# A change to a kernel

A Trainium2 kernel in raw Bass. Each change is traced through the code before it is run; then its result is given, and at the end why.

## The inputs

From the reference program:

~~~python
kernel_name = 'mk_xattn_ffn_d4_seqx_r8_65de11'
~~~

The reference program's inputs, by name, type and shape:

~~~text
x: float32 [2, 256, 512]
ctx_4096: float32 [2, 512, 512]
mask_1x1xSxS2_ff0: float32 [1, 1, 256, 512]
L0_xattn_x1_scale: float32 [1]
L0_xattn_x1_zp: float32 [1]
L0_xattn_x2_scale: float32 [1]
L0_xattn_x2_zp: float32 [1]
L0_ffn_qweight: int32 [8, 512, 16]
L0_ffn_lut4: float32 [512, 16]
L0_ffn_lut8: float32 [512, 256]
L0_ffn_bias: float32 [512]
L1_xattn_Wq_d: float32 [512, 64]
L1_xattn_W_qk: float32 [64, 512]
L1_xattn_Wkv_d: float32 [512, 32]
L1_xattn_Wv_u: float32 [32, 512]
L1_ffn_w_gate: float32 [1376, 512]
L1_ffn_w_up: float32 [1376, 512]
L1_ffn_w_down: float32 [512, 1376]
L1_ffn_s_gate: float32 [1]
L1_ffn_s_up: float32 [1]
L1_ffn_s_down: float32 [1]
L2_xattn_q_proj_w: float32 [4096, 512]
L2_xattn_k_proj_w: float32 [1024, 512]
L2_xattn_v_proj_w: float32 [1024, 512]
L2_xattn_o_proj_w: float32 [512, 4096]
L2_xattn_q_norm_w: float32 [128]
L2_xattn_k_norm_w: float32 [128]
L2_ffn_router_weight: float32 [64, 512]
L2_ffn_router_bias: float32 [64]
L2_ffn_expert_bias: float32 [64, 512]
L3_xattn_conv_w: float32 [1, 2, 7]
L3_xattn_bn_gamma: float32 [1]
L3_xattn_bn_beta: float32 [1]
L3_ffn_Wb: float32 [512, 512]
L3_ffn_bias: float32 [512]
L3_ffn_Wr: float32 [8, 512]
L3_ffn_A: float32 [8, 16, 512]
L3_ffn_Bm: float32 [8, 512, 16]
~~~

## The kernel

This version passes the check below. Parts that the changes do not touch are left out, as marked.

~~~python
from contextlib import ExitStack
import numpy as np
import concourse.bass as bass
from concourse import mybir
F32, BF16, I32, F32R = mybir.dt.float32, mybir.dt.bfloat16, mybir.dt.int32, mybir.dt.float32r
ALU = mybir.AluOpType
ACT = mybir.ActivationFunctionType
AX = mybir.AxisListType
P = 128
B, SEQ, D = 2, 256, 512
CTX = 512
TILES = B * SEQ // P
TPB = SEQ // P
KT = D // P
CTILES = B * CTX // P
# ... lines 16 to 18 left out
BANKS = 8
class Own:
    def __init__(self, engine, semaphore):
        self.engine, self.semaphore, self.count = engine, semaphore, 0
# ... lines 23 to 25 left out
    def wait(self):
        self.engine.wait_ge(self.semaphore, self.count)
class Core:
    def __init__(self, nc, stack):
        self.nc, self.stack, self.norms, self.turned, self.label = nc, stack, 0, 0, ""
        self.used, self.stale = [], []
        sb = self.sbuf
        self.x = sb("x", [P, TILES, D], F32)
        self.xn = sb("xn", [P, TILES, D], F32)
        self.xnT = sb("xnT", [P, KT, TILES * P], F32)
        self.ctxT = sb("ctxT", [P, KT, B * CTX], F32)
        self.ident = sb("ident", [P, P], F32)
# ... lines 38 to 45 left out
        self.bank = [stack.enter_context(nc.psum_tensor(f"bank{i}", [P, 512], F32)) for i in range(BANKS)]
        self.vown = Own(nc.vector, self.keep("vector_own"))
        self.pown = Own(nc.gpsimd, self.keep("gpsimd_own"))
        self.aown = Own(nc.scalar, self.keep("scalar_own"))
# ... lines 50 to 71 left out
    def keep(self, name):
        return self.stack.enter_context(self.nc.semaphore(name))
# ... lines 74 to 76 left out
def after(step, steps=1):
# ... lines 78 to 82 left out
        self.engine, self.semaphore, self.i, self.per, self.base, self.count = engine, semaphore, i, per, base, 0
# ... lines 84 to 86 left out
    def wait(self):
        value = self.base + self.count
        self.engine.wait_ge(self.semaphore, value if self.i is None else self.i * self.per + value)
class StepOwn:
    def __init__(self, engine, semaphore, step, per):
        self.engine, self.semaphore, self.step, self.per, self.count = engine, semaphore, step, per, 0
# ... lines 93 to 95 left out
    def wait(self):
        self.engine.wait_ge(self.semaphore, at(self.step, self.per, self.count))
# ... lines 98 to 109 left out
def norm_rows(k, n):
    v = k.nc.vector
    v.wait_ge(k.rstd_ready, n + 1)
    for t in range(TILES):
        v.tensor_scalar(k.xn[:, t, :], k.x[:, t, :], k.meanvar[:, t, 0:1], k.rstd[:, t:t + 1],
                        ALU.subtract, ALU.mult).then_inc(k.xn_ready, 1)
# ... lines 116 to 134 left out
def tile_norms_vector(k, n, ready=None):
    v, own = k.nc.vector, k.vown
# ... lines 137 to 149 left out
    def rows(t):
        v.wait_ge(k.tile_rstd, TILES * n + t + 1)
        v.tensor_scalar(k.xn[:, t, :], k.x[:, t, :], k.meanvar[:, t, 0:1], k.rstd[:, t:t + 1],
                        ALU.subtract, ALU.mult).then_inc(k.tile_xn, 1)
# ... lines 154 to 170 left out
    v, own = k.nc.vector, k.vown
# ... lines 172 to 176 left out
def tile_rows_vector(k, n, t):
    v = k.nc.vector
    v.wait_ge(k.tile_rstd, TILES * n + t + 1)
    v.tensor_scalar(k.xn[:, t, :], k.x[:, t, :], k.meanvar[:, t, 0:1], k.rstd[:, t:t + 1],
                    ALU.subtract, ALU.mult).then_inc(k.tile_xn, 1)
# ... lines 182 to 199 left out
        sb = lambda name, shape, dtype: k.sbuf("tw_" + name, shape, dtype, stack)
# ... lines 201 to 254 left out
def ternary_totals_tensor(k, bank):
    tw, pe = k.ternary, k.nc.tensor
    pe.wait_ge(tw.summed, len(tw.PIECES))
    pe.matmul(bank[:, 0:len(tw.PIECES)], k.ones[:, :], tw.total[:, :], start=True, stop=True).then_inc(tw.total_psum, 1)
# ... lines 259 to 263 left out
        last = k.vown(v.tensor_reduce(tw.sums[:, w:w + 1], bank[:, tw.FIRST_OF[w]:tw.FIRST_OF[w + 1]], AX.X, ALU.add))
# ... lines 265 to 311 left out
def layer0(k, dram):
# ... lines 313 to 321 left out
    with ExitStack() as s:
# ... lines 323 to 352 left out
        S_ = {x: k.sem(f"l0_{x}") for x in names}
        WT, C, X, Y, KEYS = k.bank[0:2], k.bank[2:4], k.bank[2:4], k.bank[4:8], (k.bank[1], k.bank[0])
        weight_bank = lambda o: (k.bank[0], k.bank[2], k.bank[3], k.bank[2])[o]
        with nc.Block(no_gpsimd_drain=True) as block:
# ... lines 357 to 370 left out
            def _(g):
# ... lines 372 to 374 left out
                g.memset(k.ident[:, :], 0.0).then_inc(S_["identity_zeroed"], 1)
# ... lines 376 to 411 left out
            def _(v):
# ... lines 413 to 451 left out
                v.tensor_tensor(diff[:, :, :], lut[:, :, 1::2], lut[:, :, 0::2], ALU.subtract).then_inc(S_["diff_ready"], 1)
# ... lines 453 to 466 left out
                for t in range(TILES):
                    v.wait_ge(S_["x_rectified"], t + 1)
                    v.tensor_scalar(k.xn[:, t, :], k.xn[:, t, :], 255.0, ROUND, ALU.min, ALU.add).then_inc(S_["x_rounded"], 1)
# ... lines 470 to 492 left out
                def update(t):
                    v.wait_ge(S_["ffn_psum"], t + 1)
                    v.tensor_tensor(k.x[:, t, :], Y[t][:, :], k.x[:, t, :], ALU.add).then_inc(S_["x_done"], 1)
                    v.wait_ge(S_["x_done"], t + 1)
# ... lines 497 to 500 left out
            def _(a):
# ... lines 502 to 558 left out
                a.copy(lw.wv[:, :], lw.raw_v[:, :]).then_inc(lw.wv_high, 1)
                for b in range(B):
                    a.wait_ge(lw.keys_psum, b + 1)
                    a.copy(lw.keysT[:, b, :], KEYS[b][:, :]).then_inc(lw.keys_high, 1)
# ... lines 563 to 568 left out
            def _(pe):
# ... lines 570 to 579 left out
                def columns(b):
# ... lines 581 to 659 left out
        self.high, self.low = k.keep("context_high"), k.keep("context_low")
def context_split(k):
    c, g = k.context, k.nc.gpsimd
    for f in range(KT):
        g.tensor_copy(c.parts[:, 0, f, :], k.ctxT[:, f, :]).then_inc(c.high, 1)
        g.wait_ge(c.high, f + 1)
        g.tensor_tensor(c.parts[:, 1, f, :], k.ctxT[:, f, :], c.parts[:, 0, f, :], ALU.subtract).then_inc(c.low, 1)
class LatentWeights:
    def __init__(self, k, stack):
        sb = lambda name, shape, dtype: k.sbuf("l1_" + name, shape, dtype, stack)
# ... lines 670 to 685 left out
def latent_weights_split(k):
# ... lines 687 to 690 left out
    g.tensor_tensor(lw.wqk[:, 1, :], lw.raw_qk[:, :], lw.wqk[:, 0, :], ALU.subtract).then_inc(lw.wqk_low, 1)
def layer1_attention(k, dram):
# ... lines 693 to 706 left out
    with ExitStack() as s:
# ... lines 708 to 718 left out
        k.flags = k.xn[:, 3, :].bitcast(BF16).rearrange("p (j c) -> p j c", j=2)
# ... lines 720 to 723 left out
        S_ = {x: k.sem(f"l1a_{x}") for x in names}
        S, T, O, Q, X = k.bank[0:3], k.bank[3:5], k.bank[5], k.bank[6], k.bank[7]
# ... lines 726 to 735 left out
        with nc.Block(no_gpsimd_drain=True) as block:
# ... lines 737 to 748 left out
            def _(pe):
# ... lines 750 to 775 left out
                def turn(u):
                    if u >= 2:
                        pe.wait_ge(S_["probsT_ready"], u - 1)
                    pe.wait_ge(S_["probs_ready"], u + 1)
                    for c in range(CPB):
                        last = pe.transpose(T[u % 2][:, c * P:(c + 1) * P], probs[:, u % 4, c * P:(c + 1) * P],
                                            k.ident[:, :])
                    last.then_inc(S_["probsT_psum"], 1)
# ... lines 784 to 946 left out
            def _(a):
# ... lines 948 to 958 left out
                def copy_turned(u):
# ... lines 960 to 964 left out
                    a.copy(probsT[:, u % 8, :, :], T[u % 2][:, :].rearrange("p (c q) -> p c q", c=CPB))\
                     .then_inc(S_["probsT_ready"], 1)
                def copy_mixed(t):
# ... lines 968 to 970 left out
                    a.copy(mixedT[:, :], O[:, :]).then_inc(S_["mixedT_ready"], 1)
# ... lines 972 to 993 left out
def layer1_ffn(k, dram):
# ... lines 995 to 997 left out
    I, IT, TAIL, wscale = INNER, IT1, TAIL1, tw.wscale
# ... lines 999 to 1001 left out
    with ExitStack() as s:
# ... lines 1003 to 1027 left out
        half = lambda h: slice(h * TPB, (h + 1) * TPB)
        G, U, T, O = k.bank[0:2], k.bank[2:4], k.bank[4:6], k.bank[6:8]
        with nc.Block(no_gpsimd_drain=True) as block:
# ... lines 1031 to 1048 left out
            def _(a):
                def x4T_copy(t):
                    a.wait_ge(x4T_psum, t + 1)
                    a.copy(x4T[:, :, t * P:(t + 1) * P],
                           T[t % 2][:, 0:256].bitcast(BF16).rearrange("p (f c) -> p f c", f=KT)).then_inc(x4T_ready, 1)
                for t in range(TILES):
                    a.wait_ge(k.tile_xn, TILES * n + t + 1)
                    a.activation(t1[:, t, :], k.xn[:, t, :], ACT.Abs, accum_out=beta[:, t:t + 1]).then_inc(beta_ready, 1)
                x4T_copy(0)
                x4T_copy(1)
                def x8T_copy(t):
                    for half, (first, last) in enumerate(((0, 8), (8, IT))):
                        a.wait_ge(x8T_psum, 2 * t + half + 1)
                        rows = P if half == 0 else TAIL
                        source = T[half][:, :].bitcast(BF16).rearrange("p (f c) -> p f c", f=8)
                        if half == 0:
                            a.copy(x8T[:, 0:8, t * P:(t + 1) * P], source).then_inc(x8T_ready, 1)
                        else:
                            k.aown(a.copy(x8T[:, 8:IT - 1, t * P:(t + 1) * P], source[:, 0:IT - 9, :]))
                            a.copy(x8T[0:TAIL, IT - 1, t * P:(t + 1) * P], source[0:TAIL, IT - 9, :])\
# ... lines 1069 to 1088 left out
            def _(v):
                own = k.vown
                tile_variance_vector(k, TILES - 1)
                def quantise4(h):
# ... lines 1093 to 1100 left out
                    for t in tiles:
                        own(v.tensor_scalar(t1[:, t, :], k.xn[:, t, :], SQRT7, binv[:, t:t + 1], ALU.mult, ALU.mult))
                    own.wait()
                    for t in tiles:
                        own(v.tensor_scalar(t1[:, t, :], t1[:, t, :], ROUND, ROUND, ALU.add, ALU.subtract))
# ... lines 1106 to 1137 left out
                def rounded(t):
                    own(v.tensor_scalar(inner[:, t % 2, :], inner[:, t % 2, :], ROUND, ROUND, ALU.add, ALU.subtract))
# ... lines 1140 to 1176 left out
            def _(pe):
                def turn4(t):
# ... lines 1179 to 1181 left out
                    for f in range(KT):
                        last = pe.transpose(T[t % 2][:, 0:256].bitcast(BF16)[:, f * P:(f + 1) * P],
# ... lines 1184 to 1187 left out
                def turn8(t):
                    pe.wait_ge(x8_ready, t + 1)
                    for f in range(IT):
# ... lines 1191 to 1194 left out
                        last = pe.transpose(T[half][:, :].bitcast(BF16)[0:rows, f % 8 * P:(f % 8 + 1) * P],
# ... lines 1196 to 1198 left out
                def gate_up(t):
                    pe.wait_ge(x4T_ready, t + 1)
                    for c, (c0, c1) in enumerate(CHUNKS):
# ... lines 1202 to 1207 left out
                        for w, bank, ready in ((GATE, G, gate_psum), (UP, U, up_psum)):
                            for f in range(KT):
                                last = pe.matmul(bank[i % 2][:, 0:c1 - c0], x4T[:, f, t * P:(t + 1) * P],
# ... lines 1211 to 1243 left out
        sb = lambda name, shape, dtype: k.sbuf("l2_" + name, shape, dtype, stack)
# ... lines 1245 to 1258 left out
def first_group_split(k):
# ... lines 1260 to 1263 left out
    for f in range(0, KT, 2):
        last = g.tensor_tensor(gw.wkv[:, 1, f:f + 2], gw.raw_kv[:, f:f + 2, :], gw.wkv[:, 0, f:f + 2], ALU.subtract)
# ... lines 1266 to 1269 left out
    for f in range(KT):
        last = g.tensor_tensor(gw.wq[:, 1, f], gw.raw_q[:, f, :], gw.wq[:, 0, f], ALU.subtract)
    last.then_inc(gw.q_low, 1)
def layer2_attention(k, dram):
    nc, n, gw = k.nc, k.tile_norms - 1, k.group_weights
    HEADS, GROUPS, HD, REP, GW = 32, GROUPS2, HD2, REP2, GW2
    STEPS = GROUPS * B
    UNITS = REP * TPB
    PAIRS = REP
    CHUNKS = 1 + TPB
    KV = CPB // 2
    COPIES = KV + TPB
# ... lines 1282 to 1294 stand in the diff
        wo = k.sbuf("wo2", [P, 2, REP, D], F32R, s)
        raw_o = gw.raw_q
        rows = k.xn
        k.flags = k.xn[:, 3, :].bitcast(BF16).rearrange("p (j c) -> p j c", j=2)
        masked = k.xnT[:, 0:2, :]
        spread = k.xnT[:, 2:4, :].rearrange("p f c -> p (f c)")
# ... lines 1301 to 1305 left out
        keysT = k.sbuf("keysT2", [P, 2, B * CTX], F32R, s)
        values = k.sbuf("values2", [P, 2, CTILES, HD], F32R, s)
        mask = k.sbuf("mask", [P, TPB, CTX], F32, s)
        weights = k.sbuf("norm_weights", [P, 2], F32, s)
        keyscale = weights
        probs = k.sbuf("probs2", [P, 3, CTX], F32, s)
# ... lines 1312 to 1320 left out
        S_ = {x: k.sem(f"l2a_{x}") for x in names}
        S, T, V, R, J = k.bank[0:2], k.bank[2:4], k.bank[4], k.bank[5], k.bank[6:8]
# ... lines 1323 to 1331 left out
        def turned(step, c):
            b, source = batch(step), R[:, :]
            if c == KEYS:
                return [keysT[:, part, b * CTX:(b + 1) * CTX] for part in range(2)], source
            return ([queriesT[:, part, :, c * P:(c + 1) * P] for part in range(2)],
                    source.rearrange("p (h q) -> p h q", h=REP))
        with nc.Block(no_gpsimd_drain=True) as block:
            @block.sync
            def _(sp):
# ... lines 1341 to 1368 left out
                with sp.Fori(0, STEPS // 2 - 1) as i:
                    run((i, 1))
                    run((i, 2))
                run((None, STEPS - 1), last=True)
# ... lines 1373 to 1376 left out
            def _(g):
                k.clear_stale()
                def kv_weights_low(step):
                    g.wait_ge(gw.kv_high, group(step) + 2)
                    g.tensor_tensor(wkv[:, 1], gw.raw_kv[:, :, :], wkv[:, 0], ALU.subtract).then_inc(gw.kv_low, 1)
                def q_weights_low(step):
                    g.wait_ge(gw.q_high, group(step) + 2)
                    g.tensor_tensor(wq[:, 1], gw.raw_q[:, :, :], wq[:, 0], ALU.subtract).then_inc(gw.q_low, 1)
                def o_weights_low(step, half):
                    heads = slice(half * REP // 2, (half + 1) * REP // 2)
                    if half == 0:
                        g.wait_ge(S_["o_high"], group(step) + 1)
                    g.tensor_tensor(wo[:, 1, heads], raw_o[:, heads], wo[:, 0, heads], ALU.subtract)\
# ... lines 1390 to 1400 left out
                def scale_heads(step, j):
                    heads = slice(2 * j, 2 * j + 2)
# ... lines 1403 to 1413 left out
                    g.tensor_tensor(headsT[:, 1, heads, :], mixed[:, heads, :], headsT[:, 0, heads, :], ALU.subtract)\
# ... lines 1415 to 1442 left out
                with g.Fori(0, STEPS // 2 - 1) as i:
                    run((i, 1))
                    run((i, 2))
                run((None, STEPS - 1), last=True)
                for j in range(2):
                    scale_heads((None, STEPS - 1), j)
            @block.tensor
            def _(pe):
# ... lines 1451 to 1472 left out
                def project_q(step, t, half):
# ... lines 1474 to 1478 left out
                    last = product((S if is_start(step) else J)[t][:, :],
                                   [[xnT2[:, a, f, token:token + P] for a in range(2)] for f in range(KT)],
# ... lines 1481 to 1497 left out
                def turn_rows(step, c):
# ... lines 1499 to 1502 left out
                    for h in range(REP):
                        last = pe.transpose(R[:, h * P:(h + 1) * P], rows[:, c, h * P:(h + 1) * P], k.ident[:, :])
                    last.then_inc(S_["rowsT_psum"], 1)
                def scores(step, u):
# ... lines 1507 to 1513 left out
                    product(S[u % 2][:, :], [[queriesT[:, a, h, token:token + P] for a in range(2)]],
                            [[keysT[:, x, b * CTX:(b + 1) * CTX] for x in range(2)]]).then_inc(S_["scores_psum"], 1)
                def turn_probs(step, u):
# ... lines 1517 to 1519 left out
                    for c in range(CPB):
                        last = pe.transpose(T[u % 2][:, c * P:(c + 1) * P], probs[:, u % 3, c * P:(c + 1) * P],
                                            k.ident[:, :])
# ... lines 1523 to 1576 left out
                start, final = (None, 0), (None, STEPS - 1)
                def turn_x(t):
# ... lines 1579 to 1581 left out
                    for f in range(KT):
                        last = pe.transpose(T[t % 2][:, f * P:(f + 1) * P], k.xn[:, t, f * P:(f + 1) * P], k.ident[:, :])
# ... lines 1584 to 1587 left out
                pe.wait_ge(k.context.low, KT)
# ... lines 1589 to 1606 left out
                with pe.Fori(0, STEPS // 2 - 1) as i:
# ... lines 1608 to 1615 left out
            def _(a):
# ... lines 1617 to 1619 left out
                def copy_kv(step, j):
                    a.wait_ge(S_["kv_psum"], at(step, KV, j + 1))
                    both = J[j][:, :].rearrange("p (r c) -> p r c", r=2)
                    a.copy(rows[:, KEYS, j * 2 * HD:(j + 1) * 2 * HD].rearrange("p (r c) -> p r c", r=2), both[:, :, 0:HD])
# ... lines 1624 to 1631 left out
                    a.copy(values[:, 0, r:r + 2, :], both[:, :, HD:2 * HD]).then_inc(S_["values_high"], 1)
                def copy_q(step, t):
                    source = (S if is_start(step) else J)[t]
                    a.wait_ge(S_["q_psum"], at(step, TPB, t + 1))
                    a.copy(rows[:, t, :], source[:, :])
# ... lines 1637 to 1640 left out
                def rowsT_high(step, c):
                    a.wait_ge(S_["rowsT_psum"], at(step, CHUNKS, TURNS.index(c) + 1))
                    (high, _), source = turned(step, c)
                    if c == KEYS:
                        a.activation(high, source, ACT.Copy, scale=keyscale[:, 0:1]).then_inc(S_["rowsT_high"], 1)
                    else:
                        a.copy(high, source).then_inc(S_["rowsT_high"], 1)
# ... lines 1648 to 1655 left out
                def probsT_high(step, u):
# ... lines 1657 to 1660 left out
                    a.copy(probsT[:, 0, p % 2, :, u % 2 * P:(u % 2 + 1) * P],
                           T[u % 2][:, :].rearrange("p (c q) -> p c q", c=CPB)).then_inc(S_["probsT_high"], 1)
                def copy_mixed(step, p):
                    a.wait_ge(S_["mix_psum"], at(step, PAIRS, p + 1))
                    a.wait_ge(S_["heads_low"], headed(after(step, -1), p // 2 + 1))
                    a.copy(mixed[:, p, :], V[:, 0:SEQ]).then_inc(S_["mix_copied"], 1)
                def kv_weights_high(group):
                    a.wait_ge(gw.kv_loaded, 16 * group + 16)
                    a.copy(wkv[:, 0], gw.raw_kv[:, :, :]).then_inc(gw.kv_high, 1)
                def q_weights_high(group, half):
                    if half == 0:
                        a.wait_ge(gw.q_loaded, 16 * group + 16)
                    tiles = slice(half * KT // 2, (half + 1) * KT // 2)
                    last = a.copy(wq[:, 0, tiles], gw.raw_q[:, tiles, :])
                    if half == 1:
                        last.then_inc(gw.q_high, 1)
                def o_weights_high(step):
                    a.wait_ge(S_["o_loaded"], 16 * group(step) + 16)
                    a.copy(wo[:, 0], raw_o[:, :, :]).then_inc(S_["o_high"], 1)
# ... lines 1680 to 1707 left out
                start, final = (None, 0), (None, STEPS - 1)
                for t in range(TILES):
                    a.wait_ge(S_["xnT_psum"], t + 1)
                    a.copy(xnT2[:, 0, :, t * P:(t + 1) * P], T[t % 2][:, :].rearrange("p (f c) -> p f c", f=KT))\
# ... lines 1712 to 1721 left out
                with a.Fori(0, STEPS // 2 - 1) as i:
# ... lines 1723 to 1727 left out
            def _(v):
                def values_low(step, j):
                    v.wait_ge(S_["values_high"], at(step, KV, j + 1))
                    r = batch(step) * CPB + 2 * j
                    v.tensor_tensor(values[:, 1, r:r + 2, :], J[j][:, :].rearrange("p (r c) -> p r c", r=2)[:, :, HD:2 * HD],
                                    values[:, 0, r:r + 2, :], ALU.subtract).then_inc(S_["values_low"], 1)
                def rowsT_low(step, c):
                    v.wait_ge(S_["rowsT_high"], at(step, CHUNKS, TURNS.index(c) + 1))
                    (high, low), source = turned(step, c)
                    if c == KEYS:
                        v.scalar_tensor_tensor(low, source, keyscale[:, 0:1], high, ALU.mult, ALU.subtract)\
                         .then_inc(S_["rowsT_low"], 1)
                    else:
                        v.tensor_tensor(low, source, high, ALU.subtract).then_inc(S_["rowsT_low"], 1)
# ... lines 1742 to 1752 left out
                def probsT_low(step, u):
                    p = u // 2
                    v.wait_ge(S_["probsT_high"], at(step, UNITS, u + 1))
                    columns = slice(u % 2 * P, (u % 2 + 1) * P)
                    v.tensor_tensor(probsT[:, 1, p % 2, :, columns], T[u % 2][:, :].rearrange("p (c q) -> p c q", c=CPB),
                                    probsT[:, 0, p % 2, :, columns], ALU.subtract).then_inc(S_["probsT_low"], 1)
# ... lines 1759 to 1762 left out
                def run(step, first=False, last=False):
                    following, before = after(step), after(step, -1)
                    own = LoopOwn(v, S_["bisection"], step[0], 2 * OWN_STEP, OWN_AT[step[1]])
                    pairs = CHOICE.get(step[1], ())
                    pieces = [(r, piece) for r in pairs for piece in range(CHOICE_PIECES)]
                    for u in range(UNITS):
# ... lines 1769 to 1791 left out
                        for r, piece in pieces[u * len(pieces) // UNITS:(u + 1) * len(pieces) // UNITS]:
                            choose_piece(k, own, r, piece)
                    if not first:
                        add_out(before, 1)
                start, final = (None, 0), (None, STEPS - 1)
                for t in range(TILES):
                    v.wait_ge(S_["xnT_high"], t + 1)
                    v.tensor_tensor(xnT2[:, 1, :, t * P:(t + 1) * P], T[t % 2][:, :].rearrange("p (f c) -> p f c", f=KT),
                                    xnT2[:, 0, :, t * P:(t + 1) * P], ALU.subtract).then_inc(S_["xnT_low"], 1)
# ... lines 1801 to 1818 left out
                with v.Fori(0, STEPS // 2 - 2) as i:
                    run((i, 1))
                    run((i, 2))
                run((None, STEPS - 3))
                run((None, STEPS - 2))
# ... lines 1824 to 1827 left out
                v.wait_ge(S_["out_added"], TPB * (STEPS + 1))
                v.wait_ge(S_["bisection"], OWN_END)
TOPK = 154
BISECT_PER_ROUND = 8 + 5
def bisection_buffers(k):
    k.flip = k.sbuf("flip", [P, CTILES], F32)
    k.counts = k.sbuf("counts", [P, CTILES], F32)
    k.found = k.sbuf("found", [P, CTILES], I32)
    k.candidate = k.sbuf("candidate", [P, CTILES], I32)
    k.bits = k.sbuf("bits", [P, 2, CTILES], I32)
    k.enough = k.sbuf("enough", [P, CTILES], F32)
    k.set_bit = k.sbuf("set_bit", [P, CTILES], I32)
    k.above = k.sbuf("above", [P, CTILES], F32)
    k.left = k.sbuf("left", [P, CTILES], F32)
def row_tile(ctxT, r):
    return ctxT[:, r // B, r % B * CTX:(r % B + 1) * CTX]
def bisection_start_count(k, own, j):
    own.wait()
    for r in (2 * j, 2 * j + 1):
        own(k.nc.vector.tensor_scalar(k.flags[:, r % 2], row_tile(k.ctxT, r), 0.0, 0.0, ALU.is_ge, ALU.add,
# ... lines 1848 to 1865 left out
def bisection_count(k, own, j):
    own.wait()
    for r in (2 * j, 2 * j + 1):
        own(k.nc.vector.tensor_scalar(k.flags[:, r % 2], row_tile(k.ctxT, r), k.candidate[:, r:r + 1].bitcast(F32), 0.0,
# ... lines 1870 to 1876 left out
CHOICE_PIECES = 5
CHOICE_COUNT = 2 + 3 + 2 + 2 + 2
def choose_piece(k, own, r, piece):
    v, two, limit = k.nc.vector, (0, 1), k.found[:, :].bitcast(F32)
    row = [row_tile(k.ctxT, r + j) for j in two]
    own.wait()
    if piece == 0:
        for j in two:
            own(v.tensor_scalar(k.flags[:, j], row[j], limit[:, r + j:r + j + 1], 0.0, ALU.is_gt, ALU.add,
                                accum_out=k.above[:, r + j:r + j + 1]))
    if piece == 1:
        for j in two:
            own(v.tensor_scalar(row[j][:, SEQ:2 * SEQ], row[j][:, 0:SEQ], limit[:, r + j:r + j + 1], None, ALU.is_equal))
        own(v.tensor_scalar(k.left[:, r:r + 2], k.above[:, r:r + 2], -1.0, float(TOPK), ALU.mult, ALU.add))
    if piece == 2:
        for j in two:
            own(v.tensor_tensor_scan(row[j][:, 0:SEQ], row[j][:, SEQ:2 * SEQ], row[j][:, SEQ:2 * SEQ], 0.0, ALU.add, ALU.max))
    if piece == 3:
        for j in two:
            own(v.scalar_tensor_tensor(row[j][:, SEQ:2 * SEQ], row[j][:, 0:SEQ], k.left[:, r + j:r + j + 1],
                                       row[j][:, SEQ:2 * SEQ], ALU.is_le, ALU.mult))
    if piece == 4:
        for j in two:
            own(v.tensor_tensor(row[j][:, 0:SEQ], k.flags[:, j, 0:SEQ], row[j][:, SEQ:2 * SEQ], ALU.add))
def chosen(k, b):
    return k.ctxT[:, :, b * CTX:b * CTX + SEQ]
# ... lines 1903 to 1916 left out
def tail(k, dram):
# ... lines 1918 to 1922 left out
    LOW = LORAS * RANK
    SCALING = 2.0
# ... lines 1925 to 1931 stand in the diff
        logits = sb("logits", [P, TILES, EXPERTS])
        expd = sb("expd", [P, TILES, EXPERTS])
# ... lines 1934 to 1950 left out
        raw_wb = sb("raw_wb", [P, KT, D])
        wb = sb("wb", [P, 2, KT, D], F32R)
        wra = sb("wra", [P, KT, LORAS + LOW])
        bm = sb("bm", [LOW, D])
        bias = sb("bias3", [P, D])
        xnT2 = sb("xnT_parts", [P, 2, KT, TILES * P], F32R)
# ... lines 1957 to 1964 left out
        low = sb("low", [P, TILES, LOW])
        lowT = sb("lowT", [LOW, TILES * P])
        names = ("router_loaded", "band_loaded", "wb_loaded", "lora_loaded", "turned_psum", "turned",
# ... lines 1968 to 1978 stand in the diff
                sp.dma_start(router[:, :, :], dram["routerT"].rearrange("(f p) e -> p f e", p=P)).then_inc(S_["router_loaded"], 16)
                sp.dma_start(rbias[:, :], dram["L2_ffn_router_bias"].unsqueeze(0).broadcast_to([P, EXPERTS]))\
# ... lines 1981 to 1986 left out
                sp.dma_start(raw_wb[:, :, :], dram["wbT"].rearrange("(f p) c -> p f c", p=P)).then_inc(S_["wb_loaded"], 16)
                sp.dma_start(wra[:, :, :], dram["wraT"].rearrange("(f p) c -> p f c", p=P)).then_inc(S_["lora_loaded"], 16)
                sp.dma_start(bias[:, :], dram["L3_ffn_bias"].unsqueeze(0).broadcast_to([P, D])).then_inc(S_["lora_loaded"], 16)
                sp.dma_start(bm[:, :], dram["bmT"]).then_inc(S_["lora_loaded"], 16)
                for t in range(TILES):
                    sp.wait_ge(S_["x_done"], t + 1)
# ... lines 1993 to 1996 left out
            def _(g):
                k.clear_stale()
                tile_norms_gpsimd(k, n0)
                g.memset(lower[:, :, :], 1.0).then_inc(S_["lower_zeroed"], 1)
                g.wait_ge(S_["lower_zeroed"], 1)
# ... lines 2002 to 2011 stand in the diff
            @block.tensor
            def _(pe):
                def keep_busy(bank, count):
                    for _ in range(count):
                        pe.matmul(k.bank[bank][:, :], k.ident16[:, :],
# ... lines 2017 to 2028 stand in the diff
                        pe.wait_ge(S_["router_loaded"], 48)
                    pe.wait_ge(S_["turned"], t + 1)
                    for f in range(KT):
                        last = pe.matmul(k.bank[2][:, t * EXPERTS:(t + 1) * EXPERTS], k.xnT[:, f, t * P:(t + 1) * P],
# ... lines 2033 to 2035 left out
                keep_busy(7, 16)
                for t in range(TILES):
# ... lines 2038 to 2044 stand in the diff
                last.then_inc(S_["denseT_psum"], 1)
                pe.wait_ge(S_["denseT_ready"], 1)
                for t in range(TILES):
                    pe.matmul(k.bank[4 + t][:, :], denseT[:, t * P:(t + 1) * P], ebias[:, :],
                              start=True, stop=True).then_inc(S_["mix_psum"], 1)
                keep_busy(3, 10)
# ... lines 2051 to 2057 stand in the diff
                    first, end = max(0, 1 - blk), min(KT, KT + 1 - blk)
                    last = pe.matmul(k.bank[2][:, first * 4:end * 4], band[:, c, blk, :],
                                     features[:, c, first + blk - 1:end + blk - 1].rearrange("p f r b -> p (f r b)"),
                                     start=j == 0, stop=j == 5)
                last.then_inc(S_["z_psum"], 1)
                for source, ready, bank, done in ((z, "z_ready", 3, "sum_psum"), (sq, "sq_ready", 0, "sumsq_psum")):
                    pe.wait_ge(S_[ready], 1)
                    pe.matmul(k.bank[bank][:, 0:16], k.ones[:, :], source[:, :, :, :].rearrange("p f r b -> p (f r b)"),
                              start=True, stop=True).then_inc(S_[done], 1)
                keep_busy(7, 20)
                for t in range(TILES):
                    pe.wait_ge(S_["gated_ready"], KT * (t // TPB + 1))
                    for f in range(KT):
                        last = pe.transpose(k.bank[4 + t][:, f * P:(f + 1) * P],
                                            gated[:, 1, f, t // TPB, t % TPB * P:(t % TPB + 1) * P], k.ident[:, :])
                    last.then_inc(S_["back_psum"], 1)
                def low_rank(t):
                    for f in range(KT):
                        last = pe.matmul(k.bank[2 + t // 2][:, t % 2 * 256:t % 2 * 256 + LORAS + LOW],
# ... lines 2077 to 2115 stand in the diff
                                    rbias[:, :].unsqueeze(1).broadcast_to([P, TILES, EXPERTS]), ALU.add))
                own.wait()
                own(v.tensor_reduce(top[:, :], logits[:, :, :], AX.X, ALU.max))
                own.wait()
                v.tensor_tensor(logits[:, :, :], logits[:, :, :], over_experts(top), ALU.subtract).then_inc(S_["shifted"], 1)
# ... lines 2121 to 2127 left out
                v.tensor_tensor(dense[:, :, :], expd[:, :, :], rest[:, :, :], ALU.subtract).then_inc(S_["dense_ready"], 1)
# ... lines 2129 to 2135 left out
                for t in range(TILES):
                    own(v.scalar_tensor_tensor(k.x[:, t, :], k.xn[:, t, :], wsum[:, t:t + 1], k.x[:, t, :],
                                               ALU.mult, ALU.add))
                own.wait()
                def mixed(t):
                    v.wait_ge(S_["mix_psum"], t + 1)
                    v.scalar_tensor_tensor(k.x[:, t, :], k.bank[4 + t][:, :], total[:, t:t + 1], k.x[:, t, :],
# ... lines 2143 to 2146 left out
                for b in range(B):
                    xnT = k.xnT[:, :, b * SEQ:(b + 1) * SEQ]
                    v.wait_ge(S_["turned"], TILES + TPB * (b + 1))
                    v.tensor_tensor(parts[:, 0, :, b], chosen(k, b), xnT, ALU.mult).then_inc(S_["parts_ready"], 1)
                    v.wait_ge(S_["parts_ready"], 2 * b + 1)
                    v.tensor_tensor(parts[:, 1, :, b], xnT, parts[:, 0, :, b], ALU.subtract).then_inc(S_["parts_ready"], 1)
# ... lines 2153 to 2155 left out
                v.wait_ge(S_["sums_ready"], BRANCHES * B)
                for branch, count in ((0, TOPK), (1, SEQ - TOPK)):
                    own(v.tensor_scalar(features[:, 1, :, branch, :], features[:, 1, :, branch, :], 1.0 / SEQ, SEQ / count,
# ... lines 2159 to 2164 stand in the diff
                v.wait_ge(S_["z_ready"], 1)
                v.wait_ge(S_["sum_psum"], 1)
                own(v.tensor_reduce(moment[:, :], k.bank[3][:, 0:16].rearrange("p (f r b) -> p r f b", f=KT, r=BRANCHES),
                                    AX.XY, ALU.add))
                own.wait()
                own(v.tensor_scalar(moment[:, :], moment[:, :], 1.0 / (B * D), None, ALU.mult))
                own.wait()
# ... lines 2172 to 2182 stand in the diff
                v.wait_ge(S_["band_loaded"], 48)
                own(v.tensor_scalar(z[:, :, :, :], z[:, :, :, :], gamma[:, 0:1], beta[:, 0:1], ALU.mult, ALU.add))
                own.wait()
# ... lines 2186 to 2196 left out
                def gated_back(t):
                    v.wait_ge(S_["back_psum"], t + 1)
                    v.tensor_tensor(k.x[:, t, :], k.bank[4 + t][:, :], k.x[:, t, :], ALU.add).then_inc(S_["x_gated"], 1)
                    v.wait_ge(S_["x_gated"], t + 1)
# ... lines 2201 to 2208 stand in the diff
                    own(v.tensor_tensor(k.x[:, t, :], k.x[:, t, :], bias[:, :], ALU.add))
                v.wait_ge(S_["low_psum"], TILES)
                for h in range(2):
                    own(v.tensor_copy(gates[:, 2 * h:2 * h + 2, :],
                                      k.bank[2 + h][:, :].rearrange("p (t c) -> p t c", t=2)[:, :, 0:LORAS]))
# ... lines 2214 to 2217 left out
                v.tensor_tensor(gates[:, :, :], gates[:, :, :], over_loras(top), ALU.subtract).then_inc(S_["gates_shifted"], 1)
# ... lines 2219 to 2230 left out
                v.wait_ge(S_["lower_ready"], 1)
# ... lines 2232 to 2246 left out
                for t in range(TILES):
                    h = k.bank[2 + t // 2][:, t % 2 * 256 + LORAS:t % 2 * 256 + LORAS + LOW]
                    v.tensor_tensor(low[:, t, :].rearrange("p (e r) -> p e r", r=RANK), h.rearrange("p (e r) -> p e r", r=RANK),
                                    weight[:, t, :].unsqueeze(2).broadcast_to([P, LORAS, RANK]), ALU.mult)\
# ... lines 2251 to 2266 stand in the diff
                a.activation(expd[:, :, :], logits[:, :, :], ACT.Exp).then_inc(S_["expd_ready"], 1)
                a.wait_ge(S_["denseT_psum"], 1)
                a.copy(denseT[:, :], k.bank[3][0:EXPERTS, :]).then_inc(S_["denseT_ready"], 1)
# ... lines 2270 to 2275 stand in the diff
                        for f in range(KT):
                            last = a.activation(gated[:, branch, f, b, :], parts[:, branch, f, b, :], ACT.Copy,
                                                accum_out=features[:, 1, f, branch, b:b + 1])
                        last.then_inc(S_["sums_ready"], 1)
                a.wait_ge(S_["relu_ready"], 1)
                a.activation(sq[:, :, :, :], z[:, :, :, :], ACT.Exp, scale=-1.0).then_inc(S_["exp_ready"], 1)
                a.wait_ge(S_["z_ready"], 2)
                for j in range(KT * B):
# ... lines 2284 to 2295 stand in the diff
    inverse = nc.dram_tensor("inverse_sums", (P, 8), F32, kind="Internal").ap()
    with ExitStack() as stack:
        k = Core(nc, stack)
# ... lines 2299 to 2315 left out
def layout(inputs):
# ... lines 2317 to 2319 left out
    a["ctxT"] = np.ascontiguousarray(ctx.reshape(B * CTX, D).T)
# ... lines 2321 to 2331 left out
    for name, source in (("w_gateT", "L1_ffn_w_gate"), ("w_upT", "L1_ffn_w_up"), ("w_downT", "L1_ffn_w_down"),
                         ("routerT", "L2_ffn_router_weight"), ("wbT", "L3_ffn_Wb")):
        a[name] = np.ascontiguousarray(a.pop(source).T)
    G, H = 8, 128
    wkv = np.stack([a.pop("L2_xattn_k_proj_w").reshape(G, H, D), a.pop("L2_xattn_v_proj_w").reshape(G, H, D)], axis=1)
    wkv = wkv.reshape(G, 2 * H, D)
    a["wkvT"] = np.ascontiguousarray(np.concatenate([wkv, wkv[:1]]).reshape(-1, D).T)
    wq = a.pop("L2_xattn_q_proj_w").reshape(G, -1, D)
    a["wqT"] = np.ascontiguousarray(np.concatenate([wq, wq[:1]]).reshape(-1, D).T)
    wo = a.pop("L2_xattn_o_proj_w").T
# ... lines 2342 to 2351 left out
    low = a.pop("L3_ffn_A")
    a["wraT"] = np.ascontiguousarray(np.concatenate([a.pop("L3_ffn_Wr").T, low.reshape(-1, D).T], axis=1))
# ... lines 2354 to 2368 left out
~~~

## The check

Each version is built for the chip and then run in the instruction-level simulator with its race detector on. The run must end, and the outputs must be finite and agree with the reference within bounds. A version can fail by a data race, a semaphore race, a deadlock, NaN or inf, wrong values, a read of memory that it has not written, or a refusal by the build. The simulator fills memory that was never written with NaN and refuses most reads of bytes that still belong to an earlier tile.

## Change 1, to the kernel above

~~~diff
--- before.py
+++ after.py
@@ -1282,13 +1282,13 @@
     SCALE = HD ** -0.5
     KEYS = TPB
     TURNS = (KEYS, 0, 1)
-    CHOICE = {STEPS - 2: (0, 2), STEPS - 1: (4,)}
+    CHOICE = {STEPS - 2: (0, 2), STEPS - 1: (4, 6)}
     OWN_STEP = 2 * BISECT_PER_ROUND
     OWN_COUNTED = (STEPS - 1) * OWN_STEP
     OWN_AT = {x: OWN_STEP * (x + 1) for x in (0, 1, 2, STEPS - 3)}
     OWN_AT[STEPS - 2] = OWN_COUNTED
     OWN_AT[STEPS - 1] = OWN_COUNTED + 2 * CHOICE_COUNT
-    OWN_END = OWN_COUNTED + 3 * CHOICE_COUNT
+    OWN_END = OWN_COUNTED + 4 * CHOICE_COUNT
     with ExitStack() as s:
         ctxT2, wq, wkv = gw.ctxT2, gw.wq, gw.wkv
         xnT2 = k.sbuf("xnT2", [P, 2, KT, TILES * P], F32R, s)
@@ -1925,7 +1925,6 @@
     out = k.out
     with ExitStack() as s:
         sb = lambda name, shape, dtype=F32: k.sbuf(name, shape, dtype, s)
-        k.flags = sb("flags", [P, 2, CTX], BF16)
         router = sb("router", [P, KT, EXPERTS])
         rbias = sb("rbias", [P, EXPERTS])
         ebias = sb("ebias", [EXPERTS, D])
@@ -1968,11 +1967,13 @@
                  "logits_psum", "shifted", "expd_ready", "dense_ready", "denseT_psum", "denseT_ready", "mix_psum", "x_mixed",
                  "parts_ready", "sums_ready", "features_ready", "z_psum", "z_ready", "sum_psum", "sq_ready",
                  "sumsq_psum", "var_ready", "rstd_ready", "relu_ready", "exp_ready", "crucial_gated", "gated_ready",
-                 "back_psum", "x_gated", "wb_high", "wb_low", "lower_zeroed", "lower_ready", "parts_low", "low_psum", "gates_shifted",
+                 "back_psum", "x_gated", "wb_high", "wb_low", "lower_zeroed", "lower_ready", "parts_high", "parts_low", "low_psum", "gates_shifted",
                  "gexp_ready", "low_ready", "lowT_psum", "lowT_ready", "out_psum", "x_done", "stored")
         S_ = {x: k.sem(f"tail_{x}") for x in names}
         T = k.bank[0:2]
-        turned_from = lambda t: T[t % 2][:, :].rearrange("p (f c) -> p f c", f=KT)
+        turn_bank = lambda n, t: k.bank[(0, 1, 6, 7)[t]] if n == 2 else T[t % 2]
+        last_bank = lambda t: k.bank[(4, 5, 0, 1)[t]]
+        turned_from = lambda n, t: turn_bank(n, t)[:, :].rearrange("p (f c) -> p f c", f=KT)
         with nc.Block(no_gpsimd_drain=True) as block:
             @block.sync
             def _(sp):
@@ -2002,10 +2003,6 @@
                 g.affine_select(out=lower[:, :, :], in_=lower[:, :, :], compare_op=ALU.is_gt, fill=0.0, base=0,
                                 pattern=[[1, LORAS], [-1, LORAS]], channel_multiplier=0).then_inc(S_["lower_ready"], 1)
                 tile_norms_gpsimd(k, n0 + 1)
-                g.wait_ge(S_["wb_loaded"], 16)
-                g.tensor_copy(wb[:, 0], raw_wb[:, :, :]).then_inc(S_["wb_high"], 1)
-                g.wait_ge(S_["wb_high"], 1)
-                g.tensor_tensor(wb[:, 1], raw_wb[:, :, :], wb[:, 0], ALU.subtract).then_inc(S_["wb_low"], 1)
                 g.wait_ge(S_["var_ready"], 1)
                 g.tensor_tensor(rstd3[:, :], moment[:, :], k.minus_half[:, 0:BRANCHES], ALU.pow).then_inc(S_["rstd_ready"], 1)
                 tile_norms_gpsimd(k, n0 + 2)
@@ -2017,12 +2014,10 @@
                                   k.ident16[:, :].unsqueeze(1).broadcast_to([P, KT, P]), start=True, stop=True)
                 def turn(n, t):
                     pe.wait_ge(k.tile_xn, TILES * (n0 + n) + t + 1)
-                    if t >= 2:
+                    if t >= 2 and n < 2:
                         pe.wait_ge(S_["turned"], TILES * n + t - 1)
-                        if n == 2:
-                            pe.wait_ge(S_["parts_low"], t - 1)
                     for f in range(KT):
-                        last = pe.transpose(T[t % 2][:, f * P:(f + 1) * P], k.xn[:, t, f * P:(f + 1) * P], k.ident[:, :])
+                        last = pe.transpose(turn_bank(n, t)[:, f * P:(f + 1) * P], k.xn[:, t, f * P:(f + 1) * P], k.ident[:, :])
                     last.then_inc(S_["turned_psum"], 1)
                 def expert_logits(t):
                     if t == 0:
@@ -2038,7 +2033,7 @@
                     turn(0, t)
                 for t in range(TILES):
                     expert_logits(t)
-                keep_busy(7, 28)
+                keep_busy(7, 18)
                 pe.wait_ge(S_["dense_ready"], 1)
                 for t in range(TILES):
                     last = pe.transpose(k.bank[3][0:EXPERTS, t * P:(t + 1) * P], dense[:, t, :], k.ident[:, :])
@@ -2051,7 +2046,7 @@
                 for t in range(TILES):
                     turn(1, t)
                 pe.wait_ge(S_["x_mixed"], TILES)
-                keep_busy(7, 64)
+                keep_busy(7, 46)
                 pe.wait_ge(S_["band_loaded"], 48)
                 pe.wait_ge(S_["features_ready"], 1)
                 for j, (blk, c) in enumerate((blk, c) for blk in (1, 0, 2) for c in range(2)):
@@ -2077,39 +2072,40 @@
                                          k.xnT[:, f, t * P:(t + 1) * P], wra[:, f, :], start=f == 0, stop=f == KT - 1)
                     last.then_inc(S_["low_psum"], 1)
                 def dense_product(t):
+                    pe.wait_ge(S_["parts_low"], t + 1)
                     for f in range(KT):
                         for i, (a, b) in enumerate(PARTS):
-                            pe.matmul(k.bank[4 + t][:, :], xnT2[:, a, f, t * P:(t + 1) * P], wb[:, b, f, :],
+                            pe.matmul(last_bank(t)[:, :], xnT2[:, a, f, t * P:(t + 1) * P], wb[:, b, f, :],
                                       start=f == 0 and i == 0, stop=False, skip_group_check=True)
                 keep_busy(3, 10)
-                turn(2, 0)
-                turn(2, 1)
+                pe.wait_ge(S_["x_gated"], TILES)
+                for t in range(TILES):
+                    turn(2, t)
+                pe.wait_ge(S_["wb_low"], KT)
+                dense_product(0)
                 pe.wait_ge(S_["lora_loaded"], 48)
                 for t in range(TILES):
-                    if t + 2 < TILES:
-                        turn(2, t + 2)
                     pe.wait_ge(S_["turned"], 2 * TILES + t + 1)
                     low_rank(t)
-                pe.wait_ge(S_["wb_low"], 1)
-                pe.wait_ge(S_["parts_low"], TILES)
-                pe.wait_ge(S_["x_gated"], TILES)
-                for t in range(TILES):
-                    dense_product(t)
+                dense_product(1)
+                dense_product(2)
                 for t in range(TILES):
                     pe.wait_ge(S_["low_ready"], t + 1)
-                    last = pe.transpose(k.bank[0][:, t * P:(t + 1) * P], low[:, t, :], k.ident[:, :])
+                    last = pe.transpose(k.bank[6][:, t * P:(t + 1) * P], low[:, t, :], k.ident[:, :])
                 last.then_inc(S_["lowT_psum"], 1)
+                dense_product(3)
                 pe.wait_ge(S_["lowT_ready"], 1)
                 for t in range(TILES):
-                    pe.matmul(k.bank[4 + t][:, :], lowT[:, t * P:(t + 1) * P], bm[:, :],
+                    pe.matmul(last_bank(t)[:, :], lowT[:, t * P:(t + 1) * P], bm[:, :],
                               start=False, stop=True, skip_group_check=True).then_inc(S_["out_psum"], 1)
             @block.vector
             def _(v):
                 own = k.vown
+                def wb_low(f):
+                    v.wait_ge(S_["wb_high"], f + 1)
+                    v.tensor_tensor(wb[:, 1, f, :], raw_wb[:, f, :], wb[:, 0, f, :], ALU.subtract).then_inc(S_["wb_low"], 1)
                 over_experts = lambda a: a[:, :].unsqueeze(2).broadcast_to([P, TILES, EXPERTS])
                 tile_norms_vector(k, n0)
-                for piece in range(CHOICE_PIECES):
-                    choose_piece(k, own, CTILES - 2, piece)
                 v.wait_ge(S_["router_loaded"], 48)
                 v.wait_ge(S_["logits_psum"], 1)
                 own(v.tensor_tensor(logits[:, :, :], k.bank[2][:, 0:TILES * EXPERTS].rearrange("p (t e) -> p t e", e=EXPERTS),
@@ -2159,6 +2155,8 @@
                                         ALU.mult, ALU.mult))
                 own.wait()
                 v.engine_nop().then_inc(S_["features_ready"], 1)
+                wb_low(0)
+                wb_low(1)
                 v.wait_ge(S_["z_psum"], 1)
                 spread = lambda a: a.unsqueeze(1).unsqueeze(3).broadcast_to([P, KT, BRANCHES, B])
                 v.tensor_copy(z[:, :, :, :].rearrange("p f r b -> p (f r b)"), k.bank[2][:, 0:16]).then_inc(S_["z_ready"], 1)
@@ -2172,11 +2170,13 @@
                 own(v.tensor_tensor(z[:, :, :, :], z[:, :, :, :], spread(moment[:, :]), ALU.subtract))
                 own.wait()
                 v.tensor_tensor(sq[:, :, :, :], z[:, :, :, :], z[:, :, :, :], ALU.mult).then_inc(S_["sq_ready"], 1)
+                wb_low(2)
                 v.wait_ge(S_["sumsq_psum"], 1)
                 own(v.tensor_reduce(moment[:, :], k.bank[0][:, 0:16].rearrange("p (f r b) -> p r f b", f=KT, r=BRANCHES),
                                     AX.XY, ALU.add))
                 own.wait()
                 v.tensor_scalar(moment[:, :], moment[:, :], 1.0 / (B * D), EPS, ALU.mult, ALU.add).then_inc(S_["var_ready"], 1)
+                wb_low(3)
                 v.wait_ge(S_["rstd_ready"], 1)
                 own(v.tensor_tensor(z[:, :, :, :], z[:, :, :, :], spread(rstd3[:, :]), ALU.mult))
                 own.wait()
@@ -2201,8 +2201,8 @@
                 tile_norms_vector(k, n0 + 2, gated_back)
                 v.wait_ge(S_["lora_loaded"], 48)
                 for t in range(TILES):
-                    v.wait_ge(S_["turned"], 2 * TILES + t + 1)
-                    v.tensor_tensor(xnT2[:, 1, :, t * P:(t + 1) * P], turned_from(t), xnT2[:, 0, :, t * P:(t + 1) * P],
+                    v.wait_ge(S_["parts_high"], t + 1)
+                    v.tensor_tensor(xnT2[:, 1, :, t * P:(t + 1) * P], turned_from(2, t), xnT2[:, 0, :, t * P:(t + 1) * P],
                                     ALU.subtract).then_inc(S_["parts_low"], 1)
                 v.wait_ge(k.tile_xn, TILES * (n0 + 3))
                 for t in range(TILES):
@@ -2251,16 +2251,17 @@
                      .then_inc(S_["low_ready"], 1)
                 for t in range(TILES):
                     v.wait_ge(S_["out_psum"], t + 1)
-                    v.tensor_tensor(k.x[:, t, :], k.bank[4 + t][:, :], k.x[:, t, :], ALU.add).then_inc(S_["x_done"], 1)
+                    v.tensor_tensor(k.x[:, t, :], last_bank(t)[:, :], k.x[:, t, :], ALU.add).then_inc(S_["x_done"], 1)
             @block.scalar
             def _(a):
                 def turned(n, t):
                     a.wait_ge(S_["turned_psum"], TILES * n + t + 1)
-                    columns = slice(t * P, (t + 1) * P)
                     if n == 2:
-                        k.aown(a.copy(xnT2[:, 0, :, columns], turned_from(t)))
-                        k.aown.wait()
-                    a.copy(k.xnT[:, :, columns], turned_from(t)).then_inc(S_["turned"], 1)
+                        a.wait_ge(S_["parts_low"], t + 1)
+                    a.copy(k.xnT[:, :, t * P:(t + 1) * P], turned_from(n, t)).then_inc(S_["turned"], 1)
+                def part_high(t):
+                    a.wait_ge(S_["turned_psum"], TILES * 2 + t + 1)
+                    a.copy(xnT2[:, 0, :, t * P:(t + 1) * P], turned_from(2, t)).then_inc(S_["parts_high"], 1)
                 for t in range(TILES):
                     turned(0, t)
                 a.wait_ge(S_["shifted"], 1)
@@ -2270,6 +2271,9 @@
                 a.wait_ge(S_["logits_psum"], 1)
                 for t in range(TILES):
                     turned(1, t)
+                a.wait_ge(S_["wb_loaded"], 16)
+                for f in range(KT):
+                    a.copy(wb[:, 0, f, :], raw_wb[:, f, :]).then_inc(S_["wb_high"], 1)
                 for b in range(B):
                     for branch in range(BRANCHES):
                         a.wait_ge(S_["parts_ready"], 2 * b + branch + 1)
@@ -2284,12 +2288,15 @@
                     f, b = j % KT, j // KT
                     a.activation(gated[:, 0, f, b, :], parts[:, 0, f, b, :], ACT.Copy, scale=z[:, f, 0, b:b + 1])\
                      .then_inc(S_["crucial_gated"], 1)
-                for t in range(TILES):
+                part_high(0)
+                for t in range(TILES):
+                    if t + 1 < TILES:
+                        part_high(t + 1)
                     turned(2, t)
                 a.wait_ge(S_["gates_shifted"], 1)
                 a.activation(gexp[:, :, :], gates[:, :, :], ACT.Exp).then_inc(S_["gexp_ready"], 1)
                 a.wait_ge(S_["lowT_psum"], 1)
-                a.copy(lowT[:, :], k.bank[0][:, :]).then_inc(S_["lowT_ready"], 1)
+                a.copy(lowT[:, :], k.bank[6][:, :]).then_inc(S_["lowT_ready"], 1)
 def build(nc, dram, out):
     ternary = [nc.dram_tensor(f"ternary{w}", (INNER, D) if w == DOWN else (D, INNER), BF16, kind="Internal").ap()
                for w in range(3)]
~~~

### Trace

1. The diff, hunk by hunk.
- Layer 2: `CHOICE` gains pair 6 at step `STEPS - 1`; `OWN_END` goes from 3 to 4 `CHOICE_COUNT`. Touches `bisection`, `k.flags`, `k.ctxT`.
- Tail: the buffer `flags` is removed.
- New semaphore `parts_high`. For n = 2 `turn_bank` is banks 0, 1, 6, 7; `last_bank` is 4, 5, 0, 1.
- GpSimd: the `wb` split goes, with its waits on `wb_loaded` and `wb_high`.
- `turn(2, t)` loses its waits on `turned` and `parts_low`.
- Two `keep_busy(7, ...)` counts shrink.
- TensorE's end is reordered; `lowT` moves to bank 6.
- VectorE: `wb_low(f)` is added, the tail's `choose_piece` removed, and the low part waits on `parts_high`.
- ScalarE: `part_high`, four `wb` copies, `turned(2, t)` waits on `parts_low`.

2. Choice counts. Pieces issue 2+3+2+2+2 = 11 `own` instructions, which equals `CHOICE_COUNT`. Step `STEPS - 2` has two pairs and ends at `OWN_COUNTED + 22`, which is `OWN_AT[STEPS - 1]`. The last step now has two pairs: +44, equal to the new `OWN_END`. With `UNITS` = 4·2 = 8 and 10 pieces the slices are 0:1, 1:2, 2:3, 3:5, 5:6, 6:7, 7:8, 8:10, so all ten run. Pair 6 uses row tiles 6 and 7, `k.ctxT[:, 3, ...]`, and columns 6:8 of `above` and `left`, inside `CTILES` = 8. Each piece opens with `own.wait()`, which orders the reuse of `k.flags` after pair 4. The attention reads `ctxT2`; the only printed other reader of `k.ctxT` is `context_split`, met by `pe.wait_ge(k.context.low, KT)` at the start. The tail's last user of `k.flags` left with the buffer. The counts agree.

3. The `wb` split. ScalarE waits `wb_loaded` 16, then raises `wb_high` to 1..4. `wb_low(f)` waits f+1, and TensorE waits `wb_low` 4 before `dense_product(0)`, which covers both parts. ScalarE's copies stand before its `sums_ready` work, which `features_ready` needs, so `wb_low(0)` cannot block. A ScalarE copy into an F32R part and a VectorE subtract into one are the forms of `a.copy(wo[:, 0], raw_o...)` and `values_low`; all operands are SBUF and no DMA casts. `keep_busy` counts touch no semaphore.

4. Cycle check for n = 2. ScalarE order: high 0, high 1, turned 0, high 2, turned 1, high 3, turned 2, turned 3. `part_high(t)` needs `turned_psum` 9+t; `turn(2, t)` needs `x_gated` 4 and `tile_xn`, both from `tile_norms_vector` ahead of VectorE's low loop. Low t needs `parts_high` t+1; turned t needs `parts_low` t+1. `low_rank(t)` needs `turned` 9+t. VectorE's `low_psum` wait comes after the low loop. No cycle forms.

5. Readers of a turn bank. High t, low t and turned t are chained by `parts_high` and `parts_low`. Concurrent pairs such as high 1 (bank 1) and low 0 (bank 0) sit on different banks, as the Trainium skill, "PSUM — Partial Sum Buffer", requires of two engines.

6. Banks 6 and 7 under `turn(2, 2)` and `turn(2, 3)`. Their last readers are `gated_back(2)` and `gated_back(3)`; `pe.wait_ge(S_["x_gated"], TILES)` now precedes all four turns. Banks 0 and 1: ScalarE's `turned(1, 3)` precedes `sums_ready`, hence `features_ready`; VectorE's `sumsq` read precedes `gated_back` through `own.wait()`. These close.

7. The dense products. Banks 4 and 5 are free after `x_gated` 4. `dense_product(2)` writes bank 0: low 0 is covered by `parts_low` 3, turned 0 by the wait `turned` 9 in the `low_rank` loop. `dense_product(3)` on bank 1 is covered by `parts_low` 4 and `turned` 12. The `lowT` transposes into bank 6 follow `turned` 12 and `low_ready`, raised after low 2. Each group starts with `start=True` in its own bank; the transposes between go to bank 6, so no open group loses its bits. The final adds wait `out_psum` t+1. `low_rank` still writes banks 2 and 3 behind the same waits.

8. The removed `k.aown.wait()`. It made ScalarE's earlier instructions complete before the copy into `k.xnT` for n = 2. Does an earlier ScalarE access touch `k.xnT`? `turned(1, t)` wrote the same columns; its completion reaches TensorE and VectorE through `turned`, and turned 2 waits on `parts_low`, raised by VectorE after `v.wait_ge(S_["turned"], TILES + TPB * (b + 1))`. VectorE's reads for `parts` precede `parts_ready`. The order holds.

9. The removed `choose_piece` block in the tail. Its waits were five `own.wait()` calls on `k.vown`, directly after `tile_norms_vector(k, n0)`. Which accesses did they order? `logits` is followed by its own `own.wait()`, which covers all earlier `own` instructions before `tensor_reduce`. The first write of `logits` touches nothing of the norm. `rows(t)` reports on `tile_xn`, not `own`. The chosen rows are read by `parts[:, 0, :, b]`; they are now written in layer 2 and complete at `v.wait_ge(S_["bisection"], OWN_END)`.

10. `k.flags` in layer 2 is `k.xn[:, 3, :]`. Does a longer choice meet another user? `rows[:, c]` uses c = 0, 1, 2 (`KEYS` = 2), not 3. `turn_x(3)` read it at the start, before `xnT_low`. The tail's first norm rewrites `k.xn[:, 3]` only after the wait on `OWN_END`, which now includes pair 6.

11. Is the threshold of rows 6 and 7 final at step `STEPS - 1`? `OWN_COUNTED` closes the bisection counts before step `STEPS - 2`, and `OWN_STEP` is unchanged. Which rounds cover which columns is in lines left out.

12. Resources. SBUF shrinks by 2 KiB per partition for `flags`. One semaphore is added; the total cannot be formed, since `k.sem` is left out. The shift of SBUF addresses changes no printed alias.

13. Neighbours of the new instructions. `wb_low(0)` and `wb_low(1)` follow `engine_nop`, write disjoint slices `wb[:, 1, f]`, and share nothing with `z`, `sq` or `moment`. ScalarE's copies write `wb[:, 0, f]`, disjoint from the `gated` activations after them. `part_high(t + 1)` and turned t touch different banks and buffers. Both SBUF inputs of `wb_low` start at partition 0.

14. Weighing. No fault follows from the printed lines: counts agree, no cycle forms, and each bank reuse has a wait. The riskiest new access is `dense_product(2)` overwriting bank 0 after three readers; it is closed by `pe.wait_ge(S_["parts_low"], t + 1)` and `pe.wait_ge(S_["turned"], 2 * TILES + t + 1)`. The remaining risk lies in omitted lines. The version should pass.

Verdict before the run: it passes the check (chance of passing: 82 in 100).

### Result

The version passed the check. It also gave the right result on a Trainium2 chip.

## Why change 1 passed

A near version failed with a data race:

~~~text
PsumBankConflict: PSUM bank conflict (core 0): DVE READ(bank0) and the earlier Activation READ(bank0) both use PSUM bank 0, partitions 0-31, and nothing orders them: the earlier instruction is Activation instruction #984 and engine DVE is only synchronized with Activation instructions through #982.
Prior Instruction I-6744 : ACT TensorCopy wait:S[tail_turned_psum]>=9 out=[dt.float32@xnT_set:[[2048, 128], [512, 4], [1, 128]]] in=[dt.float32@bank0_set:[[512, 128], [1, 512]]]  update:S[tail_turned]++1
[cut]
~~~

From that version to this one:

~~~diff
--- before.py
+++ after.py
@@ -2257,4 +2257,6 @@
                 def turned(n, t):
                     a.wait_ge(S_["turned_psum"], TILES * n + t + 1)
+                    if n == 2:
+                        a.wait_ge(S_["parts_low"], t + 1)
                     a.copy(k.xnT[:, :, t * P:(t + 1) * P], turned_from(n, t)).then_inc(S_["turned"], 1)
                 def part_high(t):
~~~

The exposed place is the turn bank for n = 2, which has three readers on two engines, as before the change: `part_high(t)` and `turned(2, t)` on ScalarE, and the subtract into `xnT2[:, 1, ...]` on VectorE.

In the earlier passing kernel ScalarE made both copies first, and VectorE waited on `turned`. The change moves VectorE's wait to `parts_high`, which covers only the first copy. The line `a.wait_ge(S_["parts_low"], t + 1)` in `turned` holds the second copy until VectorE's read is complete.

The rule comes from the Trainium skill, "PSUM — Partial Sum Buffer": two engines may not use one bank and quadrant at once, reads against reads included. The message applies the same rule.

The near version lacks that wait. Its message names I-6744, the copy from `bank0` into `xnT` under `tail_turned_psum` >= 9. That is `TILES * 2 + 0 + 1`, so `turned(2, 0)`. The DVE read is cut from the message; it is likely the subtract for t = 0. DVE is synchronized only through #982, and the copy is #984, which fits the order `part_high(0)`, `part_high(1)`, `turned(2, 0)`.

By that page colliding reads return wrong data and the run ends with status 1004; the near version on a chip: not run.

The trace in hindsight. One clause of step 2 is too strong: `context_split` is not the only other printed reader of `k.ctxT`, since `chosen(k, b)` reads it in the tail. Step 9 covers that read by the wait on `OWN_END`, so the verdict does not suffer. Step 5 decided it: high, low and turned are "chained by `parts_high` and `parts_low`", the very order the near version lacks. Step 14 named `dense_product(2)` on bank 0 as riskiest instead; the near run points at the readers of step 5. The counts of step 2 recount: 11 per pair, 44 for four, ten pieces over eight units.

Among the steps resting on left-out lines: 2 (`REP2`, other readers of `k.ctxT`), 4 and 6 (the inside of `tile_norms_vector`), 11 and 12. The result settles the doubts of 11 (thresholds of rows 6 and 7) and 12 (semaphore total) for these inputs.

To carry over. When a change moves one engine's wait from the last reader of a PSUM bank to an earlier one, list every ScalarE and VectorE read of that bank and check that each cross-engine pair is ordered by a semaphore, reads against reads included.
